# A change to a kernel

A Trainium2 kernel in raw Bass. Each change is traced through the code before it is run; then its result is given, and at the end why.

## The inputs

The reference program's inputs, by name, type and shape:

~~~text
L0_attn_x: float32 [1, 1024, 256]
L0_attn_Wq: float32 [16, 256, 16]
L0_attn_bq: float32 [16, 16]
L0_attn_Wk: float32 [16, 256, 16]
L0_attn_bk: float32 [16, 16]
L0_attn_Wv: float32 [16, 256, 16]
L0_attn_bv: float32 [16, 16]
L0_attn_Wo: float32 [256, 256]
L0_attn_bo: float32 [256]
L0_ffn_router_w: float32 [32, 256]
L0_ffn_router_b: float32 [32]
L0_ffn_gate_w: float32 [32, 192, 256]
L0_ffn_up_w: float32 [32, 192, 256]
L0_ffn_down_w: float32 [32, 256, 192]
L0_ffn_shared_gate_w: float32 [192, 256]
L0_ffn_shared_up_w: float32 [192, 256]
L0_ffn_shared_down_w: float32 [256, 192]
L1_attn_wq: float32 [256, 256]
L1_attn_wk: float32 [256, 256]
L1_attn_wv: float32 [256, 256]
L1_attn_wo: float32 [256, 256]
L1_ffn_w_norm: float32 [256]
L1_ffn_w_router: float32 [256, 32]
L1_ffn_w_gate: float32 [32, 256, 176]
L1_ffn_w_up: float32 [32, 256, 176]
L1_ffn_w_down: float32 [32, 176, 256]
L1_ffn_sw_gate: float32 [256, 704]
L1_ffn_sw_up: float32 [256, 704]
L1_ffn_sw_down: float32 [704, 256]
L1_ffn_w_shared_gate: float32 [256, 1]
~~~

## The kernel

This version passes the check below. Parts that the changes do not touch are left out, as marked.

~~~python
import numpy as np
import concourse.bass as bass
from concourse import mybir
from contextlib import ExitStack
F32 = mybir.dt.float32
BF16 = mybir.dt.bfloat16
I32 = mybir.dt.int32
U32 = mybir.dt.uint32
ALU = mybir.AluOpType
ACT = mybir.ActivationFunctionType
AX = mybir.AxisListType
P = 128
T = 1024
NT = T // P
D = 256
KD = D // P
H = 16
DH = D // H
HG = 4
NG = H // HG
CH = 512
NC = T // CH
TPC = CH // P
E = 32
K = 4
SCALE = DH ** -0.5
LN_EPS = 1e-5
RMS_EPS = 1e-6
BIG = 1.0e30
SKIP = float(1 << 20)
CAP = 128
PARTS = 3
Q_PARTS = (0, 0, 0, 1, 1, 1, 2)
K_PARTS = (0, 1, 2, 0, 1, 2, 0)
COPY_ORDER = (((0, 0), (0, 1), (1, 0), (0, 2), (1, 1), (1, 2)), ((0, 0), (1, 0), (0, 1), (1, 1), (0, 2), (1, 2)))
LIST_AFTER = (3, 7)
HM = H // KD
NPROD = 7
KQ = NPROD * DH
NSH = 2
KX = KQ + NSH
GP = HG * DH
INTER = (192, 176)
SHARED = (192, 704)
HALF = P // 2
FULL = 1
SFULL = tuple(w // P for w in SHARED)
UPC = 2 * FULL + 1
EW = KD * UPC * P + D
SHARED_AT = (0, NC * (SFULL[0] + 1))
TILES = (64, 32)
E0 = (0, TILES[0])
NR = (E, E + 1)
RING = 4
ROW_RING = 8
OUT_RING = 4
LAG = RING - 1
ROWS_EARLY = ROW_RING + 2 * LAG - 1
SPARE = 16
QUARTERS = 4
QT = NT // QUARTERS
R0 = (0, TILES[0] // ROW_RING)
SLOTS_AT = D
GATES_AT = D + K
W = D + 2 * K
def exp_steps():
    out = [(0, b) for b in range(TPC)]
    for b in range(TPC):
        out += [(1, b), (1, TPC + b)]
    return out
STEPS = exp_steps()
NSTEP = len(STEPS)
def max_units():
    units = []
    for i in range(NT):
        if i >= TPC:
            units += [(0, i, hh, 1, 0, CH) for hh in range(HG)]
        w = (i % TPC + 1) * P
        n = {1: 4, 2: 2, 3: 1, 4: 1}[w // P]
        units += [(1, i, hh, n, (i // TPC) * CH, w) for hh in range(0, HG, n)]
    return units
MAX_UNITS = max_units()
NMAX = len(MAX_UNITS)
CHUNK_UNITS = [sum(u[1] < TPC * (c + 1) for u in MAX_UNITS) for c in range(NC)]
RB = 3
PB = 3
OWN_RATE, NEXT_RATE = 5, (5, 4, 4, 4)
OWN_AHEAD, NEXT_AHEAD = 6, 10
LATE_K = {4: (6, 0), 7: (6, 1), 10: (7, 0), 13: (7, 1)}
ROWS_AT = (6, NSTEP - 2)
# ... lines 91 to 126 left out
SCHEDULE = schedule()
UNITS = [x for x in SCHEDULE if x[0] in ("max", "rows", "turn")]
UNIT_NO = {x: n for n, x in enumerate(UNITS)}
EMPTIED = [sum(y[0] != "rows" for y in UNITS[:n + 1]) for n in range(len(UNITS))]
ROWS_DONE = [sum(y[0] == "rows" for y in UNITS[:n + 1]) for n in range(len(UNITS))]
DIAGONAL = [b >= TPC * c for c, b in STEPS]
def masked_steps(st):
    g, s = divmod(st, NSTEP)
    return g * sum(DIAGONAL) + sum(DIAGONAL[:s + 1])
NORMS = (("attention0a", TPC), ("attention0b", TPC), ("output0", NT), ("experts0", TPC), ("sum0", NT),
         ("attention1", TPC), ("output1", NT), ("experts1", NT), ("sum1", NT))
SCALED = {name: n + 1 for n, (name, _) in enumerate(NORMS)}
NORMED = {name: sum(t for _, t in NORMS[:n]) for n, (name, _) in enumerate(NORMS)}
DVE_PARTS = ((0, 0), (0, 1))
POOL_PARTS = ((1, 0), (1, 1))
TURNS = tuple(f"{x}{L}" for L in range(2) for x in ("a", "y", "f"))
def shared_bank(L, i):
    return (6 if L == 1 and i < TPC else 0) + i % 2
def up_bank(L, u, x):
    return (0, 2, 3, 7)[u] + x * (1, 0, 3, 0)[u] if L == 0 else 2 * (u % 2) + x
def turned(tag):
    return KD * TURNS.index(tag)
class Chain:
    def __init__(self, eng, sem):
        self.eng, self.sem, self.n = eng, sem, 0
    def step(self, ins):
        self.n += 1
        ins.then_inc(self.sem, 1)
    def wait(self, back=0):
        self.eng.wait_ge(self.sem, self.n - back)
    def link(self, ins):
        self.step(ins)
        self.wait()
def build(nc, a, out):
    ctx = ExitStack()
    with ctx:
        sems = {}
        def S(name):
            if name not in sems:
                sems[name] = ctx.enter_context(nc.semaphore(name))
            return sems[name]
        def left(L, m, j, part):
            who, those = ("pool", POOL_PARTS) if (m, j) in POOL_PARTS else ("dve", DVE_PARTS)
            return S(f"left{part}_{who}"), len(those) * L + those.index((m, j)) + 1
        def max_rows(eng, L, g, c):
            for j in range(NSH):
                eng.dma_start(QA[KQ + j:KQ + j + 1, HG * g:HG * (g + 1), c * CH:(c + 1) * CH],
                              mT[HG * j:HG * (j + 1), c * CH:(c + 1) * CH]).then_inc(S(f"max_rows{L}_{c}"), 16)
        def take_part(eng, L, m, j, part):
            eng.wait_ge(S(f"parts_p{part}_{L}"), 2 * m + j + 1)
            q = qkf(m, j)
            eng.tensor_tensor(q if part == 1 else by_rows(part_of(m, j, 2)), q, by_rows(part_of(m, j, part - 1)),
                              ALU.subtract)\
               .then_inc(left(L, m, j, part)[0], 1)
        def sb(name, shape, dt=F32):
            return ctx.enter_context(nc.sbuf_tensor(name, shape, dt))
        token_rows = [nc.dram_tensor(f"token_rows{L}", (T, W), F32).ap() for L in range(2)]
        outs = [nc.dram_tensor(f"outs{L}", (K * T + SPARE * TILES[0], D), F32).ap() for L in range(2)]
        xres = sb("xres", [P, NT, D])
        xn = sb("xn", [P, NT, W])
        xT = sb("xT", [P, KD, T])
        hb = sb("hb", [P, NT, D])
        identf = sb("identf", [P, P])
        identb = sb("identb", [P, P], BF16)
        mask_q = sb("mask_q", [P, P], BF16)
        before = sb("before", [P, P], BF16)
        ones = sb("ones", [P, P], BF16)
        stats = sb("stats", [P, NT, 6])
        mv = sb("mv", [P, NT, 2])
# ... lines 196 to 208 left out
        V = sb("V", [P, NT, H, 32])
# ... lines 210 to 214 left out
        QA = sb("QA", [P, H, T], BF16)
        KA = sb("KA", [P, H, T], BF16)
        X = sb("X", [P, 10240])
        def by_rows(t):
            return t.rearrange("p (c n) -> p c n", n=D)
# ... lines 220 to 223 left out
        def qkf(m, j):
            return xn[:, TPC * j:TPC * (j + 1), 0:D] if m else qk_first[:, j, :, :]
        def part_of(m, j, part):
            return (parts_first[:, j, part, :], (parts_q, parts_k)[j][:, part, :])[m]
# ... lines 228 to 249 left out
        onehot = X[:, 8192:9216].rearrange("p (t k e) -> p t k e", t=NT, k=K)
        prod = X[:, 9216:10240].rearrange("p (t k e) -> p t k e", t=NT, k=K)
# ... lines 252 to 255 left out
        at_place = Vf[:, 0:2048].bitcast(BF16).rearrange("p (t k n) -> p t k n", t=NT, k=K)
        def token_parts(L):
            return Vf[:, 2048:2048 + NT * K * TILES[L]].bitcast(BF16)\
                .rearrange("p (t k a n) -> p t k a n", t=NT, k=K, a=2)
        in_tile = X[:, 9216:10240].bitcast(BF16).rearrange("p (t k n) -> p t k n", t=NT, k=K)
        empty = sb("empty", [P, D])
        own_first = sb("own_first", [P, ROW_RING])
# ... lines 263 to 283 left out
        picked = sb("picked", [P, NT, E], BF16)
# ... lines 285 to 302 left out
        ps = ctx.enter_context(nc.psum_tensor("ps", [P, 8, CH], F32))
        block = ctx.enter_context(nc.Block())
        @block.sync
        def _(sp):
# ... lines 307 to 310 left out
            def attention_weights(L):
                sp.dma_start(w_qkv[:, :, :, :], a[f"qkv{L}"].rearrange("a (k p) n -> p a k n", p=P))\
                  .then_inc(S(f"w_qkv{L}"), 16)
            def output_weights(L):
                sp.dma_start(w_o[:, :, :], a[f"wo{L}"].rearrange("(k p) n -> p k n", p=P)).then_inc(S(f"w_o{L}"), 16)
            def row_of(dst, name, sem):
                n = dst.shape[1]
                sp.dma_start(dst[:, :], a[name].rearrange("(o n) -> o n", o=1).broadcast_to([P, n])).then_inc(sem, 16)
            def expert_constants(L):
                n, f = (2 * SFULL[L] + 1) * P, SFULL[L]
                sp.dma_start(w_rt[:, :, 0:NR[L]], a[f"router{L}"].rearrange("(k p) n -> p k n", p=P))\
                  .then_inc(S(f"w_router{L}"), 16)
                sp.dma_start(w_sgu[:, :, 0:n], a[f"sgu{L}"]).then_inc(S(f"w_shared{L}"), 16)
                sp.dma_start(w_sdn[:, 0:f, :], a[f"sdn{L}"][0:f * P, :].rearrange("(c p) n -> p c n", p=P))\
                  .then_inc(S(f"w_shared{L}"), 16)
                sp.dma_start(w_sdn[0:SHARED[L] - f * P, f, :], a[f"sdn{L}"][f * P:SHARED[L], :])\
                  .then_inc(S(f"w_shared{L}"), 16)
            def zero_outs():
                for k in range(K):
                    sp.dma_start(outs[1][k * T:(k + 1) * T, :].rearrange("(t p) d -> p t d", p=P),
                                 empty[:, 0:D].rearrange("p (o d) -> p o d", o=1).broadcast_to([P, NT, D]))\
                      .then_inc(S("outs_zero"), 16)
            attention_weights(0)
            sp.dma_start(bias_qkv[:, :, :], a["bqkv"]).then_inc(S("bias_qkv"), 16)
            for L in range(2):
# ... lines 336 to 340 left out
                for x in range(NSH):
                    sp.dma_start(KA[KQ + x:KQ + x + 1, :, :], ones[:, :]).then_inc(S(f"k_ones{L}"), 16)
                for m in range(KD):
                    for e in range(2):
# ... lines 345 to 356 left out
                for g in range(NG):
                    for c in range(NC if g else 0):
                        sp.wait_ge(S(f"maxT{L}"), NC * g + c + 1)
                        max_rows(sp, L, g, c)
                        if g == 1 and c == 0:
                            output_weights(L)
                            if L == 0:
                                sp.dma_start(bias_o2[:, :, :], a["bo"].rearrange("(o a n) -> o a n", o=1, a=1)
                                             .broadcast_to([1, 2, D])).then_inc(S("bias_o"), 16)
                                row_of(b_rt, "router_b", S("bias_o"))
                                row_of(w_nm, "w_norm", S("bias_o"))
# ... lines 368 to 376 left out
                def expert_in(r, e):
                    sp.dma_start(w_ex[:, r, :], a[f"ex{L}"][bass.ds(e, 1)].rearrange("o p n -> (o p) n"))\
                      .then_inc(S(f"w_{r}"), 16)
                def rest_in(r, e):
                    at = HALF * (r % 2)
                    sp.dma_start(w_rest[at:at + HALF, r // 2, :], a[f"dn{L}"][bass.ds(e, 1)].rearrange("o p n -> (o p) n"))\
                      .then_inc(S(f"w_{r}"), 16)
                def expert_of(i):
                    return i if L == 1 else sp.value_load(texp_i[0:1, bass.ds(i, 1)], min_val=0, max_val=E - 1)
                def rows_out():
                    by_token = token_rows[L].rearrange("(t p) n -> p t n", p=P)
                    if L == 0:
                        sp.wait_ge(S("normed"), NORMED["experts0"] + TPC)
                        sp.wait_ge(S("normed_dve"), TPC)
                    else:
                        sp.wait_ge(S("xn_f1"), NT)
                    sp.dma_start(by_token[:, :, 0:D], xn[:, :, 0:D]).then_inc(S("rows_out"), 16)
                    sp.wait_ge(S(f"slot_no{L}"), 1)
                    sp.dma_start(by_token[:, :, D:W], xn[:, :, D:W]).then_inc(S("rows_out"), 16)
# ... lines 396 to 426 left out
        def _(pool):
# ... lines 428 to 464 left out
            for L in range(2):
# ... lines 466 to 470 left out
                else:
                    pool.wait_ge(*left(1, 0, 1, 2))
                    for j in range(2):
# ... lines 474 to 476 left out
                        ch.link(pool.tensor_tensor(by_rows(swapped_late[:, j, :]), by_rows(swapped_late[:, j, :]),
                                                   by_rows(sin_t[:, :]), ALU.mult))
                        pool.tensor_tensor(qkf(1, j), by_rows(cos_late), by_rows(swapped_late[:, j, :]), ALU.add)\
                            .then_inc(S("roped"), 1)
                        pool.wait_ge(S("roped"), 2 + j + 1)
# ... lines 482 to 489 left out
                    off = b * P - c * CH
                    block_p = probs[:, st % PB, :, off:off + P]
                    pool.wait_ge(S(f"exp{L}"), 2 * st + 2)
                    pool.affine_select(out=block_p, in_=block_p, compare_op=ALU.is_ge, fill=0.0, base=0,
                                       pattern=[[0, HG], [1, P]], channel_multiplier=-1).then_inc(S(f"masked{L}"), 1)
                pool.wait_ge(S(f"attn_proj{L}"), NT)
                f = SFULL[L]
                pool.memset(acts[HALF:P, f * T:(f + 1) * T], 0.0).then_inc(S("zero_rest"), 1)
                pool.memset(w_sdn[HALF:P, f, :], 0.0).then_inc(S("zero_rest"), 1)
                for x in range(2):
                    no = HALF * (1 - x)
                    pool.memset(eact[no:no + HALF, x::2, P:2 * P], 0.0).then_inc(S("zero_rest"), 1)
                def rows_in(i):
                    r = i % ROW_RING
                    if i >= ROW_RING:
                        pool.wait_ge(S("e_tr"), E0[L] + i - ROW_RING + 1)
                        pool.wait_ge(S("e_pick"), E0[L] + i - ROW_RING + 1)
                    pool.indirect_dma_start(
                        out=rows[:, r, :], out_offset=None, in_=token_rows[L],
                        in_offset=bass.IndirectOffsetOnAxis(ap=row_of_slot[L][:, i:i + 1], axis=0),
                        bounds_check=T - 1, oob_is_err=False).then_inc(S(f"rows_{r}"), 16)
                def rows_to_outs(i):
                    pool.wait_ge(S("e_sb"), E0[L] + i + 1)
                    pool.indirect_dma_start(
                        out=outs[L], out_offset=bass.IndirectOffsetOnAxis(ap=token[L][:, i:i + 1], axis=0),
                        in_=erows[:, i % OUT_RING, :], in_offset=None,
                        bounds_check=K * T + SPARE * TILES[0] - 1, oob_is_err=False).then_inc(S(f"written_{i % OUT_RING}"), 16)
                pool.wait_ge(S("tokens"), L + 1)
                pool.wait_ge(S("rows_out"), 32 * (L + 1))
                for i in range(ROWS_EARLY):
# ... lines 520 to 527 left out
        def _(pe):
            pe.wait_ge(S("consts"), 1)
            def turn_out(tag, n):
                return S("xT_act" if n == 0 else "xT_dve"), turned(tag) + KD
            def transposes(tag, src, ready):
                for n in range(NC):
                    pe.wait_ge(*ready[n])
                    for k in range(KD):
                        for i in range(TPC):
                            mm = pe.transpose(ps[:, KD * n + k, i * P:(i + 1) * P],
                                              src[:, TPC * n + i, k * P:(k + 1) * P], identf[:, :])
                        mm.then_inc(S("turned"), 1)
            for L in range(2):
# ... lines 541 to 544 left out
                def qk_product(u, k):
                    m, j, n = u // 4, u // 2 % 2, u % 2
                    if k == 0 and m == 0:
                        pe.wait_ge(*turn_out(f"a{L}", n))
                    elif k == 0:
                        pe.wait_ge(S(f"v_sb{L}"), 2 * (u - 4) + 2)
                    mm = pe.matmul(ps[:, 4 + u % 4, :], w_qkv[:, j, k, m * P:(m + 1) * P],
                                   xT[:, k, n * CH:(n + 1) * CH], start=(k == 0), stop=(k == KD - 1))
                    if k == KD - 1:
                        mm.then_inc(S(f"qk_ps{L}"), 1)
                def qk_unit(u):
                    for k in range(KD):
                        qk_product(u, k)
# ... lines 558 to 627 left out
                def seed_output(bank):
                    pe.matmul(ps[:, bank, :], ones_row[:, :], bias_o2[:, :, :], start=True, stop=False)
# ... lines 630 to 679 left out
                nsc = SFULL[L] + 1
                def shared_up(u, those=(0, 1)):
                    n, j = divmod(u, nsc)
                    if L == 1 and u >= 2:
                        pe.wait_ge(S(f"s_act{L}"), u - 1)
                    those = those if j < SFULL[L] else those[:1]
                    for x in those:
                        col = (x * SFULL[L] + j if j < SFULL[L] else 2 * SFULL[L]) * P
                        for k in range(KD):
                            mm = pe.matmul(ps[:, up_bank(L, u, x), :], w_sgu[:, k, col:col + P],
                                           xT[:, k, n * CH:(n + 1) * CH], start=(k == 0), stop=(k == KD - 1))
                    if those[-1] == 1 or j == SFULL[L]:
                        mm.then_inc(S("s_gu"), 1)
                if L == 0:
                    shared_up(0, (0,))
                else:
                    shared_up(0)
                    shared_up(1)
                pe.wait_ge(S(f"picked{L}"), NC)
                if L == 0:
                    for j in range(NT):
                        mm = pe.matmul(ps[0:E, 5, 0:1], picked[:, j, :], ones[:, 0:1], start=(j == 0), stop=(j == NT - 1))
                    mm.then_inc(S("counts"), 1)
                for i in range(NT):
                    for j in range(i + 1):
                        mm = pe.matmul(ps[:, 4, i * E:(i + 1) * E], (ones if j < i else before)[:, :],
                                       picked[:, j, :], start=(j == 0), stop=(j == i))
                mm.then_inc(S(f"ranks{L}"), 1)
                if L == 0:
                    pe.wait_ge(S("upto_n"), 1)
                    pe.matmul(ps[:, 5, E:2 * E], ones[0:E, :], upto_n[:, 0:E], start=True, stop=True)
                    pe.matmul(ps[0:E, 5, 2 * E:2 * E + 1], upto_n[:, E:2 * E], ones[0:E, 0:1], start=True, stop=True)\
                      .then_inc(S("begins"), 1)
                    shared_up(0, (1,))
                    pe.wait_ge(S("after_end"), 1)
                    pe.matmul(ps[0:1, 5, P:P + TILES[0]], ones[0:E, 0:1], after_end[:, :], start=True, stop=True)\
                      .then_inc(S("texp_ps"), 1)
                    shared_up(1)
                def list_tokens():
                    wide = 2 * TILES[L]
                    parts = token_parts(L)
                    for q in range(QUARTERS):
                        pe.wait_ge(S("token_hi"), NT * L + QT * (q + 1))
                        pe.wait_ge(S("listed"), 2 * QUARTERS * L + 2 * (q + 1))
                        for i in range(QT * q, QT * (q + 1)):
                            for k in range(K):
                                mm = pe.matmul(ps[:, 5, 2 * P:2 * P + wide], at_place[:, i, k, :],
                                               parts[:, i, k, :, :].rearrange("p a n -> p (a n)"),
                                               start=(i == 0 and k == 0), stop=(i == NT - 1 and k == K - 1))
                    mm.then_inc(S("token_ps"), 1)
                for u in range(2, nsc * NC):
                    shared_up(u)
                    if u == LIST_AFTER[L]:
                        list_tokens()
                actv = acts[:, 0:nsc * T].rearrange("p (c t) -> p c t", c=nsc)
                pe.wait_ge(S("zero_rest"), 4 * (L + 1))
                def shared_down(i):
                    pe.wait_ge(S(f"s_act{L}"), nsc * (i // TPC + 1))
                    if i >= 2:
                        pe.wait_ge(S("sh_sb"), NT * L + i - 1)
                    for j in range(nsc):
                        mm = pe.matmul(ps[:, shared_bank(L, i), 0:D], actv[:, j, i * P:(i + 1) * P], w_sdn[:, j, :],
                                       start=(j == 0), stop=(j == nsc - 1))
                    mm.then_inc(S("sh_down"), 1)
                for i in range(TPC):
                    shared_down(i)
                def e_transpose(blk, r, first):
                    i = blk * ROW_RING + r
                    pe.wait_ge(S(f"rows_{r}"), 16 * (R0[L] + blk + 1))
                    if not (first and r < 2):
                        pe.wait_ge(S("rowsT"), E0[L] + i - 1)
                    for k in range(KD):
                        mm = pe.transpose(ps[:, r % 2, k * P:(k + 1) * P], rows[:, r, k * P:(k + 1) * P], identf[:, :])
                    mm.then_inc(S("e_tr"), 1)
                def e_up(blk, r, first):
                    i = blk * ROW_RING + r
                    pe.wait_ge(S("rowsT"), E0[L] + i + 1)
                    pe.wait_ge(S(f"w_{r}"), 32 * (R0[L] + blk + 1))
                    if not (first and r < RING):
                        pe.wait_ge(S("e_act"), 2 * (E0[L] + i - RING + 1))
                    for m in range(UPC):
                        for k in range(KD):
                            col = (k * UPC + m) * P
                            mm = pe.matmul(ps[:, 2 + r % RING, m * P:(m + 1) * P], w_ex[:, r, col:col + P],
                                           rowsT[:, r % RING, k, :], start=(k == 0), stop=(k == KD - 1))
                    mm.then_inc(S("e_up"), 1)
                def e_down(blk, r, first):
                    i = blk * ROW_RING + r
                    pe.wait_ge(S("e_act"), 2 * (E0[L] + i) + 2)
                    if not (first and r < 2):
                        pe.wait_ge(S("e_sb"), E0[L] + i - 1)
                    pe.matmul(ps[:, 6 + r % 2, 0:D], eact[:, r % RING, 0:P], w_ex[:, r, KD * UPC * P:EW],
                              start=True, stop=False)
                    mm = pe.matmul(ps[:, 6 + r % 2, 0:D], eact[:, r % RING, P:2 * P], w_rest[:, r // 2, :],
                                   start=False, stop=True)
                    mm.then_inc(S("e_down"), 1)
                def e_block(blk, first, last):
                    for r in range(ROW_RING):
                        ahead, behind = r + LAG, r - LAG
                        if not (last and ahead >= ROW_RING):
                            e_transpose(blk + ahead // ROW_RING, ahead % ROW_RING, first and ahead < ROW_RING)
                        e_up(blk, r, first)
                        if not (first and behind < 0):
                            e_down(blk + behind // ROW_RING, behind % ROW_RING, first)
# ... lines 784 to 797 left out
        def _(act):
            for L in range(2):
                def xT_copy(tag):
                    for k in range(KD):
                        act.wait_ge(S("turned"), NC * turned(tag) + k + 1)
                        if tag == "y0":
                            ins = nc.scalar.activation(xT[:, k, 0:CH], ps[:, k, :], ACT.Identity,
                                                       bias=bias_qkv[:, 2, k:k + 1])
                        else:
                            ins = nc.scalar.activation(xT[:, k, 0:CH], ps[:, k, :], ACT.Copy)
                        ins.then_inc(S("xT_act"), 1)
                def norm(i, dst, src):
                    nc.scalar.activation(dst, src, ACT.Identity, bias=shift[:, i:i + 1], scale=rstd[:, i:i + 1])\
                      .then_inc(S("normed"), 1)
                if L == 1:
                    nc.scalar.activation(exp_of_one[:, :], ones[:, 0:1], ACT.Exp)
                    act.wait_ge(S("summed0"), NC)
                    nc.scalar.activation(V[:, :, :, DH + 1:].rearrange("p t h d -> p (t h) d"),
                                         empty[:, 0:1].rearrange("p (a b) -> p a b", a=1)
                                         .broadcast_to([P, NT * H, 32 - DH - 1]), ACT.Copy).then_inc(S("v_pad"), 1)
                    nc.scalar.activation(V[:, :, :, DH:DH + 1].rearrange("p t h d -> p (t h d)"), ones[:, 0:NT * H], ACT.Copy)\
                      .then_inc(S("v_pad"), 1)
# ... lines 820 to 826 left out
                def qk_out(u):
                    m, j, n = u // 4, u // 2 % 2, u % 2
                    act.wait_ge(S(f"qk_ps{L}"), u + 1)
                    dst = qkf(m, j)[:, 2 * n:2 * n + 2, :]
                    src = by_rows(ps[:, 4 + u % 4, :])
                    if L == 0:
                        ins = nc.scalar.activation(dst, src, ACT.Identity, bias=bias_qkv[:, j, m:m + 1])
                    else:
                        ins = nc.scalar.activation(dst, src, ACT.Copy)
                    ins.then_inc(S(f"qk_sb{L}"), 1)
                def split(m, j, part):
                    n = 2 * m + j
                    if part == 0 and L == 0:
                        act.wait_ge(S(f"qk_sb{L}"), (n + 1) * NC)
                    if part == 0 and L == 1:
                        act.wait_ge(S("roped"), n + 1)
                    if part == 1:
                        act.wait_ge(*left(L, m, j, 1))
                    nc.scalar.activation(by_rows(part_of(m, j, part)), qkf(m, j), ACT.Copy)\
                      .then_inc(S(f"parts_p{part + 1}_{L}"), 1)
                def v_out(q):
                    act.wait_ge(S(f"v_ps{L}"), 2 * q + 2)
                    for i in (2 * q, 2 * q + 1):
                        nc.scalar.activation(V[:, i, :, 0:DH],
                                             ps[:, 4 + q, i % 2 * D:(i % 2 + 1) * D].rearrange("p (h d) -> p h d", h=H),
                                             ACT.Copy).then_inc(S(f"v_sb{L}"), 1)
# ... lines 853 to 881 left out
                def exps(st, p):
                    c, b = STEPS[st % NSTEP]
                    off = max(0, b * P - c * CH)
                    act.wait_ge(S(f"sc{L}"), 2 * st + p + 1)
                    if p == 0 and st >= PB:
                        act.wait_ge(S(f"pv{L}"), st - PB + 1)
                    nc.scalar.activation(probs[:, st % PB, 2 * p:2 * p + 2, off:CH], ps[:, 4 + 2 * p:6 + 2 * p, off:CH],
                                         ACT.Exp, scale=SCALE).then_inc(S(f"exp{L}"), 1)
                def pv_copy(n):
                    g, c = divmod(n, NC)
                    act.wait_ge(S(f"pv{L}"), NSTEP * g + (TPC if c == 0 else NSTEP))
                    if n >= 2:
                        act.wait_ge(S(f"unit{L}"), UNIT_NO[("turn", n - 2)] + 1)
                    nc.scalar.activation(pv_sb[:, n % 2, :], ps[:, RB, :], ACT.Copy).then_inc(S(f"pv_sb{L}"), 1)
# ... lines 896 to 938 left out
                for u in range(nsc * NC):
                    if u == 2:
                        if L == 0:
                            act.wait_ge(S("in_tile"), 1)
                        for i in range(NT):
                            for k in range(K):
# ... lines 945 to 956 left out
                def shared_out(tiles):
                    for i in tiles:
                        act.wait_ge(S("sh_down"), i + 1)
                        nc.scalar.activation(shout[:, i, :], ps[:, shared_bank(L, i), 0:D], ACT.Copy)\
                            .then_inc(S("sh_sb"), 1)
                if L == 0:
                    shared_out(range(TPC))
                def e_tile(blk, r, first):
                    i = blk * RING + r
                    act.wait_ge(S("e_tr"), E0[L] + i + 1)
                    if not first:
                        act.wait_ge(S("e_up"), E0[L] + i - RING + 1)
                    nc.scalar.activation(rowsT[:, r, :, :].rearrange("p k n -> p (k n)"),
                                         ps[:, r % 2, 0:D], ACT.Copy).then_inc(S("rowsT"), 1)
                def e_silu(blk, r, first):
                    i = blk * RING + r
                    act.wait_ge(S("e_up"), E0[L] + i + 1)
                    if not first:
                        act.wait_ge(S("e_act"), 2 * (E0[L] + i - RING + 1))
                    nc.scalar.activation(esilu[:, r, 0:P], ps[:, 2 + r, 0:P], ACT.Silu).then_inc(S("e_silu"), 1)
                    nc.scalar.activation(esilu[HALF:HALF + erest, r, P:2 * P], ps[0:erest, 2 + r, 2 * P:3 * P],
                                         ACT.Silu).then_inc(S("e_silu"), 1)
                def e_block(blk, first, last):
                    for r in range(RING):
                        ahead = r + LAG
                        if not (last and ahead >= RING):
                            e_tile(blk + ahead // RING, ahead % RING, first and ahead < RING)
                        e_silu(blk, r, first)
# ... lines 985 to 996 left out
        def _(dve):
            ch = Chain(dve, S("dve_own"))
            v = nc.vector
            def inv_sqrt(dst, src, eps, t0, t1):
                y, half, sq, big = (t[:, t0:t1] for t in (dst, rs_half, rs_sq, rs_big))
                ch.step(v.tensor_scalar(sq, src, eps, None, ALU.add))
# ... lines 1003 to 1011 left out
                ch.link(v.scalar_tensor_tensor(y, sq, 1.5, y, ALU.add, ALU.mult))
            def scales(t0, t1):
                ch.wait()
                for i in range(t0, t1):
                    ch.step(v.bn_aggr(mv[:, i, :], stats[:, i, :]))
                ch.wait()
                inv_sqrt(rstd, mv[:, t0:t1, 1], LN_EPS, t0, t1)
                v.scalar_tensor_tensor(shift[:, t0:t1], mv[:, t0:t1, 0], -1.0, rstd[:, t0:t1], ALU.mult, ALU.mult)\
                 .then_inc(S("scaled"), 1)
# ... lines 1021 to 1035 left out
            def norm_second_half():
                for i in range(TPC, NT):
                    v.tensor_scalar(xn[:, i, 0:D], xres[:, i, :], mv[:, i, 0:1], rstd[:, i:i + 1],
                                    ALU.subtract, ALU.mult).then_inc(S("normed_dve"), 1)
            def xT_copy(tag):
                for k in range(KD):
                    dve.wait_ge(S("turned"), NC * turned(tag) + KD + k + 1)
                    if tag == "y0":
                        dve.wait_ge(S("bias_qkv"), 16)
                        ins = v.tensor_scalar(xT[:, k, CH:T], ps[:, KD + k, :], bias_qkv[:, 2, k:k + 1], None, ALU.add)
                    else:
                        ins = v.tensor_copy(xT[:, k, CH:T], ps[:, KD + k, :])
                    ins.then_inc(S("xT_dve"), 1)
            halves = (list(range(0, TPC)), list(range(TPC, NT)))
            for L in range(2):
# ... lines 1051 to 1058 left out
                def turn_pairs(j, m):
                    swap = [x ^ HG for x in range(32)]
                    return v.stream_shuffle(by_rows((swapped_late if m else swapped)[:, j, :]), qkf(m, j), swap)
                if L == 1:
                    dve.wait_ge(S("rope"), 32)
                    for j in range(2):
# ... lines 1065 to 1070 left out
                        ch.link(v.tensor_tensor(by_rows(by_cos[:, j, :]), q, by_rows(cos_t[:, :]), ALU.mult))
                        v.tensor_tensor(q, by_rows(by_cos[:, j, :]), by_sin, ALU.add).then_inc(S("roped"), 1)
                if L == 0:
                    take_part(dve, 0, 0, 0, 1)
# ... lines 1075 to 1077 left out
                def turn_later(j):
                    dve.wait_ge(S("qk_sb1"), (2 + j + 1) * NC)
                    turn_pairs(j, 1).then_inc(S("swapped"), 1)
# ... lines 1081 to 1134 left out
                for n, tiles in enumerate(halves):
                    t0, t1 = tiles[0], tiles[-1] + 1
                    dve.wait_ge(S(f"logits_ps{L}"), n + 1)
                    lps = ps[:, 4 + n, 0:TPC * NR[L]].rearrange("p (t e) -> p t e", t=TPC)
                    if L == 0:
                        ch.link(v.tensor_tensor(
                            lg[:, t0:t1, 0:E], lps,
                            b_rt[:, :].rearrange("p (o e) -> p o e", o=1).broadcast_to([P, TPC, E]), ALU.add))
                    else:
                        ch.link(v.tensor_copy(lg[:, t0:t1, :], lps))
                    for i in tiles:
                        ch.step(v.max(top[:, i, :], lg[:, i, 0:E]))
                    ch.wait()
                    for i in tiles:
                        ch.step(v.max_index(tix[:, i, :], top[:, i, :], lg[:, i, 0:E]))
                    if n == NC - 1:
                        v.tensor_tensor(gate[:, :, :], top[:, :, 0:K], top[:, :, 0:1].broadcast_to([P, NT, K]),
                                        ALU.subtract).then_inc(S(f"less_top{L}"), 1)
                    ch.wait()
                    ch.link(v.tensor_copy(tixf[:, t0:t1, :], tix[:, t0:t1, 0:K]))
                    ch.link(v.tensor_tensor(
                        onehot[:, t0:t1],
                        iota_e[:, :].rearrange("p (a b e) -> p a b e", a=1, b=1).broadcast_to([P, TPC, K, E]),
                        tixf[:, t0:t1, :].rearrange("p t (k o) -> p t k o", o=1).broadcast_to([P, TPC, K, E]),
                        ALU.is_equal))
                    with nc.allow_low_precision(reason="zeros and ones"):
                        v.tensor_reduce(picked[:, t0:t1, :], onehot[:, t0:t1].rearrange("p t k e -> p t e k"), AX.X,
                                        ALU.add).then_inc(S(f"picked{L}"), 1)
                srest, erest = SHARED[L] - SFULL[L] * P, HALF
                nsc = SFULL[L] + 1
                actv = acts[:, 0:nsc * T].rearrange("p (c t) -> p c t", c=nsc)
                def shared_mult(u):
                    n, j = divmod(u, nsc)
                    dve.wait_ge(S("s_silu"), SHARED_AT[L] + u + 1)
                    if j < SFULL[L]:
                        ins = v.tensor_tensor(actv[:, j, n * CH:(n + 1) * CH], ps[:, up_bank(L, u, 1), :],
                                              ssilu[:, u % 2, :], ALU.mult)
                    else:
                        up = slice(HALF, HALF + srest)
                        ins = v.tensor_tensor(actv[0:srest, j, n * CH:(n + 1) * CH], ps[up, up_bank(L, u, 0), :],
                                              ssilu[up, u % 2, :], ALU.mult)
                    ins.then_inc(S(f"s_act{L}"), 1)
                if L == 0:
                    dve.wait_ge(S("counts"), 1)
                    ch.link(v.tensor_copy(cnt[:, :], ps[0:E, 5, 0:1]))
                    ch.link(v.tensor_scalar(levels[:, :], lev[0:E, :], cnt[:, 0:1], None, ALU.is_lt))
                    ch.link(v.tensor_reduce(ntile[:, :], levels[:, :], AX.X, ALU.add))
                    v.tensor_scalar(upto_n[:, :], upto[:, :, :].rearrange("p a e -> p (a e)"), ntile[:, 0:1], None,
                                    ALU.mult).then_inc(S("upto_n"), 1)
                else:
                    v.tensor_tensor(gall[:, :, :], lg[:, :, 0:E], top[:, :, 0:1].broadcast_to([P, NT, E]),
                                    ALU.subtract).then_inc(S("less_top1"), 1)
                dve.wait_ge(S(f"gate_exp{L}"), 1 + L)
                ch.link(v.tensor_reduce(gsum[:, :], gate[:, :, :] if L == 0 else gall[:, :, :], AX.X, ALU.add))
                ch.link(v.reciprocal(gsum[:, :], gsum[:, :]))
                if L == 0:
                    ch.link(v.tensor_scalar(gsum[:, :], gsum[:, :], 1.8, None, ALU.mult))
                ch.link(v.tensor_tensor(xn[:, :, GATES_AT:W], gate[:, :, :],
                                        gsum[:, :].rearrange("p (t o) -> p t o", o=1).broadcast_to([P, NT, K]), ALU.mult))
                if L == 1:
                    dve.wait_ge(S("sgate"), 1)
                    ch.link(v.tensor_scalar(sgate[:, :], sgate[:, :], 1.0, 0.5, ALU.add, ALU.mult))
                    shared_mult(0)
                    shared_mult(1)
                dve.wait_ge(S(f"ranks{L}"), 1)
                rank = ps[:, 4, 0:NT * E].rearrange("p (t e) -> p t e", t=NT)
                if L == 0:
                    dve.wait_ge(S("begins"), 1)
                    ch.step(v.tensor_scalar(tbeg[:, :], ps[:, 5, E:2 * E], float(P), None, ALU.mult))
                    ch.link(v.tensor_copy(tend[:, :], ps[0:E, 5, 2 * E:2 * E + 1]))
                    v.tensor_scalar(after_end[:, :], iota_t[0:E, :], tend[:, 0:1], None, ALU.is_ge)\
                     .then_inc(S("after_end"), 1)
                    ins = v.tensor_tensor(dest[:, :, :], rank,
                                          tbeg[:, :].rearrange("p (o e) -> p o e", o=1).broadcast_to([P, NT, E]), ALU.add)
                else:
                    ch.step(v.tensor_scalar(dest[:, :, :], rank, CAP - 0.5, SKIP, ALU.is_gt, ALU.mult))
                    ch.link(v.tensor_scalar(tbeg[:, :], iota_e[:, :], float(CAP), None, ALU.mult))
                    ch.link(v.tensor_tensor(dest[:, :, :], dest[:, :, :], rank, ALU.add))
                    ins = v.tensor_tensor(dest[:, :, :], dest[:, :, :],
                                          tbeg[:, :].rearrange("p (o e) -> p o e", o=1).broadcast_to([P, NT, E]), ALU.add)
                ins.then_inc(S("dest_done"), 1)
                dve.wait_ge(S("dest_done"), L + 1)
                ch.link(v.tensor_tensor(prod[:, :, :, :], onehot[:, :, :, :],
                                        dest[:, :, :].rearrange("p t (o e) -> p t o e", o=1)
                                        .broadcast_to([P, NT, K, E]), ALU.mult))
                ch.link(v.tensor_reduce(slot[:, :, :], prod[:, :, :, :], AX.X, ALU.add))
                v.tensor_copy(xn[:, :, SLOTS_AT:GATES_AT], slot[:, :, :]).then_inc(S(f"slot_no{L}"), 1)
                parts = token_parts(L)
                def token_lo(q):
                    those = slice(QT * q, QT * (q + 1))
                    v.tensor_scalar(parts[:, those, :, 1, :], (in_tile if L == 0 else onehot)[:, those, :, :],
                                    own_first[:, 0:1], None, ALU.mult).then_inc(S("listed"), 1)
                def at_places(q):
                    those = slice(QT * q, QT * (q + 1))
                    v.tensor_tensor(at_place[:, those, :, :],
                                    iota_p[:, :].rearrange("p (a b n) -> p a b n", a=1, b=1).broadcast_to([P, QT, K, P]),
                                    place[:, those, :].rearrange("p t (k o) -> p t k o", o=1)
                                    .broadcast_to([P, QT, K, P]), ALU.is_equal).then_inc(S("listed"), 1)
                def tokens():
                    n = TILES[L]
                    less, fill, token_row = token_less[:, 0:n], filler[:, 0:n], token_rows_i[:, 0:n]
                    dve.wait_ge(S("token_ps"), L + 1)
                    ch.link(v.tensor_copy(fill, ps[:, 5, 2 * P + n:2 * P + 2 * n]))
                    ch.link(v.tensor_tensor(less, ps[:, 5, 2 * P:2 * P + n], fill, ALU.add))
                    ch.link(v.scalar_tensor_tensor(fill, less, 0.0, spare_row[:, 0:n], ALU.is_equal, ALU.mult))
                    ch.link(v.scalar_tensor_tensor(token[L][:, :], less, float(K * T), fill, ALU.add, ALU.add))
                    ch.step(v.tensor_scalar(token_row, token[L][:, :], T - 1, None, ALU.bitwise_and))
                    ch.link(v.tensor_scalar(fill, less, 0.0, row_limit[:, 0:1], ALU.is_equal, ALU.mult))
                    v.tensor_tensor(row_of_slot[L][:, :], token_row, fill, ALU.add).then_inc(S("tokens"), 1)
                if L == 0:
                    dve.wait_ge(S("texp_ps"), 1)
                    v.tensor_scalar(texp_i[:, :], ps[0:1, 5, P:P + TILES[0]], float(E - 1), None, ALU.min)\
                     .then_inc(S("tile_expert"), 1)
                    ch.link(v.tensor_copy(slot_i, slot[:, :, :]))
                    ch.step(v.tensor_scalar(place_i, slot_i, P - 1, None, ALU.bitwise_and))
                    ch.link(v.tensor_scalar(tile_i, slot_i, 7, None, ALU.arith_shift_right))
                    ch.step(v.tensor_copy(place, place_i))
                    ch.link(v.tensor_copy(tile_no, tile_i))
                    v.tensor_tensor(in_tile, iota_t[:, :].rearrange("p (a b n) -> p a b n", a=1, b=1)
                                    .broadcast_to([P, NT, K, TILES[0]]),
                                    tile_no.rearrange("p t (k o) -> p t k o", o=1).broadcast_to([P, NT, K, TILES[0]]),
                                    ALU.is_equal).then_inc(S("in_tile"), 1)
                    dve.wait_ge(S("in_tile"), 1)
                    for q in range(QUARTERS):
                        token_lo(q)
                        at_places(q)
                    shared_mult(0)
                    shared_mult(1)
                    tokens()
                    shared_mult(2)
                    shared_mult(3)
                else:
                    ch.link(v.scalar_tensor_tensor(place, tixf[:, :, :], float(-CAP), slot[:, :, :],
                                                   ALU.mult, ALU.add))
                    for u in range(2, nsc * NC):
                        if u - 2 < QUARTERS:
                            token_lo(u - 2)
                            at_places(u - 2)
                        shared_mult(u)
                        if u == LIST_AFTER[1] + 1:
                            tokens()
                    def gated(tiles):
                        for i in tiles:
                            dve.wait_ge(S("sh_down"), NT + i + 1)
                            v.scalar_tensor_tensor(shout[:, i, :], ps[:, shared_bank(L, i), 0:D], sgate[:, i:i + 1], hb[:, i, :],
                                                   ALU.mult, ALU.add).then_inc(S("sh_sb"), 1)
                    gated(range(TPC))
                ch.link(v.tensor_copy(own[:, :], own_first[:, :]))
                def e_pick(blk, r):
                    dve.wait_ge(S(f"rows_{r}"), 16 * (R0[L] + blk + 1))
                    v.scalar_tensor_tensor(mine[:, r, :], rows[:, r, SLOTS_AT:GATES_AT], own[:, r:r + 1],
                                           rows[:, r, GATES_AT:W], ALU.is_equal, ALU.mult).then_inc(S("e_pick"), 1)
                def e_gate(blk, r):
                    i = blk * ROW_RING + r
                    dve.wait_ge(S("e_pick"), E0[L] + i + 1)
                    v.tensor_reduce(egate[:, r:r + 1], mine[:, r, :], AX.X, ALU.add)\
                     .then_inc(S("e_gate"), 1)
                def e_mult(blk, r, first):
                    i = blk * ROW_RING + r
                    dve.wait_ge(S("e_silu"), 2 * (E0[L] + i) + 2)
                    if not (first and r < RING):
                        dve.wait_ge(S("e_down"), E0[L] + i - RING + 1)
                    bank = 2 + r % RING
                    v.tensor_tensor(eact[:, r % RING, 0:P], ps[:, bank, P:2 * P], esilu[:, r % RING, 0:P], ALU.mult)\
                     .then_inc(S("e_act"), 1)
                    up = slice(HALF, HALF + erest)
                    at = HALF * (r % 2)
                    v.tensor_tensor(eact[at:at + erest, r % RING, P:2 * P], ps[up, bank, 2 * P:3 * P],
                                    esilu[up, r % RING, P:2 * P], ALU.mult).then_inc(S("e_act"), 1)
                def e_out(blk, r, first):
                    i = blk * ROW_RING + r
                    dve.wait_ge(S("e_down"), E0[L] + i + 1)
                    dve.wait_ge(S("e_gate"), E0[L] + i + 1)
                    if not (first and r < OUT_RING):
                        dve.wait_ge(S(f"written_{r % OUT_RING}"),
                                    16 * (E0[L] // OUT_RING + ROW_RING // OUT_RING * blk + r // OUT_RING))
                    v.tensor_scalar(erows[:, r % OUT_RING, :], ps[:, 6 + r % 2, 0:D], egate[:, r:r + 1], None,
                                    ALU.mult).then_inc(S("e_sb"), 1)
                def e_block(blk, first, last):
                    for r in range(ROW_RING):
# ... lines 1315 to 1318 left out
                        if not last and ahead == ROW_RING - 1:
                            dve.wait_ge(S("e_pick"), E0[L] + blk * ROW_RING + ROW_RING)
                            v.tensor_scalar(own[:, :], own[:, :], float(ROW_RING * P), None, ALU.add).then_inc(S("own"), 1)
                            dve.wait_ge(S("own"), L * (TILES[0] // ROW_RING - 1) + blk + 1)
                        e_gate(blk, r)
# ... lines 1324 to 1353 left out
def kernel(**inputs):
# ... lines 1355 to 1359 left out
    def by_four(w):
        s = w.shape[:-1]
        return np.swapaxes(w.reshape(s + (NG, HG, DH)), -1, -2).reshape(s + (D,))
# ... lines 1363 to 1374 left out
    def up(gate, upw):
        n = gate.shape[-1] // P * P
        fill = [(0, 0)] * (gate.ndim - 1) + [(0, HALF - (gate.shape[-1] - n))]
        both = np.concatenate([gate[..., :n], upw[..., :n], np.pad(gate[..., n:], fill), np.pad(upw[..., n:], fill)],
                              axis=-1)
        return np.swapaxes(both.reshape(both.shape[:-2] + (KD, P, both.shape[-1])), -3, -2)
    def expert(gate, upw, down):
        return np.concatenate([up(gate, upw).reshape(E, P, -1), down[:, :P]], axis=-1)
# ... lines 1383 to 1395 left out
    d["cos"] = np.tile(np.repeat(np.cos(ang).T, HG, axis=0), (2, 1)).astype(np.float32)
    d["sin"] = np.tile(np.repeat((np.sin(ang) * sign).T, HG, axis=0), (2, 1)).astype(np.float32)
    nc = bacc.Bacc("TRN2", target_bir_lowering=False, num_devices=1)
    arrays, args = {}, {}
    for name, x in d.items():
        x = np.ascontiguousarray(x)
        arrays[f"in_{name}"] = x
        args[name] = nc.dram_tensor(f"in_{name}", x.shape, mybir.dt.from_np(x.dtype), kind="ExternalInput").ap()
    out = nc.dram_tensor("out_x", (T, D), F32, kind="ExternalOutput").ap()
# ... lines 1405 to 1408 left out
~~~

## The check

Each version is built for the chip and then run in the instruction-level simulator with its race detector on. The run must end, and the outputs must be finite and agree with the reference within bounds. A version can fail by a data race, a semaphore race, a deadlock, NaN or inf, wrong values, a read of memory that it has not written, or a refusal by the build. The simulator fills memory that was never written with NaN and refuses most reads of bytes that still belong to an earlier tile.

## Change 1, to the kernel above

~~~diff
--- before.py
+++ after.py
@@ -178,6 +178,9 @@
             eng.tensor_tensor(q if part == 1 else by_rows(part_of(m, j, 2)), q, by_rows(part_of(m, j, part - 1)),
                               ALU.subtract)\
                .then_inc(left(L, m, j, part)[0], 1)
+        def count_picks(eng, ch, t0, t1):
+            ch.link(eng.tensor_tensor(prod[:, t0:t1, 0:2, :], onehot[:, t0:t1, 0:2, :], onehot[:, t0:t1, 2:4, :], ALU.add))
+            return eng.tensor_tensor(picked[:, t0:t1, :], prod[:, t0:t1, 0, :], prod[:, t0:t1, 1, :], ALU.add)
         def sb(name, shape, dt=F32):
             return ctx.enter_context(nc.sbuf_tensor(name, shape, dt))
         token_rows = [nc.dram_tensor(f"token_rows{L}", (T, W), F32).ap() for L in range(2)]
@@ -499,6 +502,19 @@
                 for x in range(2):
                     no = HALF * (1 - x)
                     pool.memset(eact[no:no + HALF, x::2, P:2 * P], 0.0).then_inc(S("zero_rest"), 1)
+                pool.wait_ge(S("zero_rest"), 4 * (L + 1))
+                pool.wait_ge(S(f"onehot{L}"), 1)
+                count_picks(pool, ch, 0, TPC).then_inc(S(f"picked{L}"), 1)
+                pool.wait_ge(*((S("in_tile"), 1) if L == 0 else (S("onehot1"), 2)))
+                for q in range(QUARTERS):
+                    those = slice(QT * q, QT * (q + 1))
+                    if q == 0:
+                        pool.wait_ge(S(f"picked{L}"), NC)
+                    else:
+                        pool.wait_ge(S("token_lo"), QUARTERS * L + q)
+                    pool.tensor_tensor(token_parts(L)[:, those, :, 1, :], (in_tile if L == 0 else onehot)[:, those, :, :],
+                                       own_first[:, 0:1].rearrange("p (a b c) -> p a b c", a=1, b=1)
+                                       .broadcast_to([P, QT, K, TILES[L]]), ALU.mult).then_inc(S("token_lo"), 1)
                 def rows_in(i):
                     r = i % ROW_RING
                     if i >= ROW_RING:
@@ -720,7 +736,8 @@
                     parts = token_parts(L)
                     for q in range(QUARTERS):
                         pe.wait_ge(S("token_hi"), NT * L + QT * (q + 1))
-                        pe.wait_ge(S("listed"), 2 * QUARTERS * L + 2 * (q + 1))
+                        pe.wait_ge(S("token_lo"), QUARTERS * L + q + 1)
+                        pe.wait_ge(S("at_place"), QUARTERS * L + q + 1)
                         for i in range(QT * q, QT * (q + 1)):
                             for k in range(K):
                                 mm = pe.matmul(ps[:, 5, 2 * P:2 * P + wide], at_place[:, i, k, :],
@@ -1152,14 +1169,14 @@
                                         ALU.subtract).then_inc(S(f"less_top{L}"), 1)
                     ch.wait()
                     ch.link(v.tensor_copy(tixf[:, t0:t1, :], tix[:, t0:t1, 0:K]))
-                    ch.link(v.tensor_tensor(
+                    v.tensor_tensor(
                         onehot[:, t0:t1],
                         iota_e[:, :].rearrange("p (a b e) -> p a b e", a=1, b=1).broadcast_to([P, TPC, K, E]),
                         tixf[:, t0:t1, :].rearrange("p t (k o) -> p t k o", o=1).broadcast_to([P, TPC, K, E]),
-                        ALU.is_equal))
-                    with nc.allow_low_precision(reason="zeros and ones"):
-                        v.tensor_reduce(picked[:, t0:t1, :], onehot[:, t0:t1].rearrange("p t k e -> p t e k"), AX.X,
-                                        ALU.add).then_inc(S(f"picked{L}"), 1)
+                        ALU.is_equal).then_inc(S(f"onehot{L}"), 1)
+                    if n == 1:
+                        dve.wait_ge(S(f"onehot{L}"), 2)
+                        count_picks(v, ch, t0, t1).then_inc(S(f"picked{L}"), 1)
                 srest, erest = SHARED[L] - SFULL[L] * P, HALF
                 nsc = SFULL[L] + 1
                 actv = acts[:, 0:nsc * T].rearrange("p (c t) -> p c t", c=nsc)
@@ -1214,22 +1231,18 @@
                                           tbeg[:, :].rearrange("p (o e) -> p o e", o=1).broadcast_to([P, NT, E]), ALU.add)
                 ins.then_inc(S("dest_done"), 1)
                 dve.wait_ge(S("dest_done"), L + 1)
+                dve.wait_ge(S(f"picked{L}"), NC)
                 ch.link(v.tensor_tensor(prod[:, :, :, :], onehot[:, :, :, :],
                                         dest[:, :, :].rearrange("p t (o e) -> p t o e", o=1)
                                         .broadcast_to([P, NT, K, E]), ALU.mult))
                 ch.link(v.tensor_reduce(slot[:, :, :], prod[:, :, :, :], AX.X, ALU.add))
                 v.tensor_copy(xn[:, :, SLOTS_AT:GATES_AT], slot[:, :, :]).then_inc(S(f"slot_no{L}"), 1)
-                parts = token_parts(L)
-                def token_lo(q):
-                    those = slice(QT * q, QT * (q + 1))
-                    v.tensor_scalar(parts[:, those, :, 1, :], (in_tile if L == 0 else onehot)[:, those, :, :],
-                                    own_first[:, 0:1], None, ALU.mult).then_inc(S("listed"), 1)
                 def at_places(q):
                     those = slice(QT * q, QT * (q + 1))
                     v.tensor_tensor(at_place[:, those, :, :],
                                     iota_p[:, :].rearrange("p (a b n) -> p a b n", a=1, b=1).broadcast_to([P, QT, K, P]),
                                     place[:, those, :].rearrange("p t (k o) -> p t k o", o=1)
-                                    .broadcast_to([P, QT, K, P]), ALU.is_equal).then_inc(S("listed"), 1)
+                                    .broadcast_to([P, QT, K, P]), ALU.is_equal).then_inc(S("at_place"), 1)
                 def tokens():
                     n = TILES[L]
                     less, fill, token_row = token_less[:, 0:n], filler[:, 0:n], token_rows_i[:, 0:n]
@@ -1256,11 +1269,10 @@
                                     ALU.is_equal).then_inc(S("in_tile"), 1)
                     dve.wait_ge(S("in_tile"), 1)
                     for q in range(QUARTERS):
-                        token_lo(q)
                         at_places(q)
                     shared_mult(0)
+                    tokens()
                     shared_mult(1)
-                    tokens()
                     shared_mult(2)
                     shared_mult(3)
                 else:
@@ -1268,7 +1280,6 @@
                                                    ALU.mult, ALU.add))
                     for u in range(2, nsc * NC):
                         if u - 2 < QUARTERS:
-                            token_lo(u - 2)
                             at_places(u - 2)
                         shared_mult(u)
                         if u == LIST_AFTER[1] + 1:
~~~

### Trace

1. The diff in order.
 - `count_picks`: new helper; writes `prod[:, t0:t1, 0:2, :]`, then `picked[:, t0:t1, :]`, reading `onehot`.
 - Pool: waits `zero_rest`, then `onehot{L}`; runs `count_picks` for tiles 0..3, increments `picked{L}`; waits `in_tile` (L=0) or `onehot1` at 2; four `token_parts` products incrementing `token_lo`.
 - PE `list_tokens`: the wait on `listed` becomes two, `token_lo` and `at_place`.
 - DVE halves loop: the one-hot increments `onehot{L}` instead of a link; the reduce goes; for n == 1 DVE waits 2 and runs `count_picks` on tiles 4..7.
 - DVE before `prod`: wait `picked{L}` at NC; `token_lo` and `parts` removed; `at_places` increments `at_place`.
 - DVE L=0 tail: `tokens()` moves ahead of `shared_mult(1)`. L=1 tail: the `token_lo(u - 2)` call goes.

2. Values of `count_picks`. K = 4, so slices 0:2 and 2:4 add to two rows, then those two add: the same sum over k as the old reduce. Shapes are [P,4,2,32], then [P,4,32]. Entries are 0 or 1 and the four picks of a token are distinct, so bf16 holds the result exactly. Does bf16 output without `allow_low_precision` matter? The removed guard wrapped a `tensor_reduce`; `take_part` already has a plain `tensor_tensor` subtract write a bf16 part. Nothing printed refuses the elementwise form.

3. Read-after-write inside `count_picks`. `ch.link` increments the chain and waits on the same engine before the second op. On Pool the Trainium skill's GPSIMD page asks for such a wait only where cores cross partitions, and both ops keep their partitions; the link supplies the wait in any case. On DVE the Trainium skill, in its VectorE page, says the drain does not make a same-engine read safe; the link supplies the semaphore. Closed.

4. The removed link after the one-hot. In trip n=0 the DVE issues `onehot[:, 0:4]` and goes on to n=1 with `lg`, `top`, `tix` and `tixf` of tiles 4..7. `tixf` was linked before the one-hot that reads it. In n=1 the DVE waits `onehot{L}` at 2 before reading tiles 4..7. Pool waits for 1: could the n=1 increment meet it first? Both increments come from DVE, which is strict FIFO, and n=1 waits on its chain several times after the first one-hot. The value 1 means tiles 0..3.

5. `picked{L}` now has two incrementing engines. Can either alone meet a wait? Every printed wait is for NC = 2, and each engine adds exactly one, so the total needs both. PE's counts and ranks wait for 2. In L=1 Pool overwrites `picked[:, 0:4]`, last read by PE's L=0 ranks; Pool has passed `attn_proj1` at NT, from the same PE queue afterwards. Closed.

6. `prod` is shared between engines. Pool uses tiles 0..3 and DVE tiles 4..7, at X[9216:9728] and X[9728:10240]. The later full `prod` write by DVE overwrites both. Is Pool's read finished? The new `dve.wait_ge(S(f"picked{L}"), NC)` stands directly before it and covers DVE's own second op too. Then `in_tile`, on the same bytes, is written after the linked reduce into `slot`. For L=1, among the earlier users were L=0 readers of `in_tile`: ACT (before `token_hi`) and Pool (before `token_lo`), both waited on by PE before `attn_proj1`. Any further alias of X in the omitted definitions cannot be checked from the print.

7. `token_lo` on Pool. For L=0 the wait `in_tile` ≥ 1 precedes reading; for L=1 `onehot1` ≥ 2 precedes q=1..3 reading tiles 2..7, and q=0. The output slice `token_parts(L)[:, those, :, 1, :]` is [P,2,4,64] or [P,2,4,32]; `onehot` has E = 32, so it matches. `own_first[:, 0:1]` becomes [P,1,1,1] and broadcasts. All operands are SBUF, so Pool may take them. DVE's `tensor_scalar` form had the same product, at most 127, exact in bf16. `own_first` is a constant whose writer is left out.

8. Could these writes hit live V bytes? Vf[2048:4096] in L=0, Vf[2048:3072] in L=1. Attention products reading V precede `attn_proj{L}` on PE, and Pool waited for that at NT. ACT's `token_hi` writes the a=0 half; Pool writes a=1: disjoint bytes. PE of L=0 `list_tokens` finishes before `token_ps`, well before V is refilled in L=1, which waits `summed0`. Closed.

9. PE counts. `token_lo`: L=0 waits 1,2,3,4; L=1 waits 5..8. Pool adds one per q, each q≥1 waiting `QUARTERS * L + q`: 1,2,3 then 5,6,7, so completions are serial across the cores. `at_place` gets one per `at_places` from DVE: 4 per layer, in FIFO order. No wait is short. Bank 5 also holds `texp` read by DVE; that read precedes `at_places` on the same queue, so PE's first list matmul follows it.

10. Does Pool's earlier blocking close a cycle? L=0: Pool needs `onehot0` and DVE's picks; PE needs `picked0`; DVE needs PE's `counts`, `ranks0`, `begins`, `texp_ps`; then DVE gives `in_tile`; then Pool gives `token_lo`; then PE lists. None of Pool's first steps needs a later one. L=1: PE runs `shared_up(0)` and `(1)`, waits `picked1`; Pool needs only `attn_proj1`, its memsets, `onehot1` and `picked1`. The chain is one-way.

11. `tokens()` ahead of `shared_mult(1)` in L=0. It waits `token_ps` = 1, after PE's `shared_up(3)`. In L=0 `shared_up` waits on no `s_act`, since that wait is under `L == 1`. ACT makes `token_hi` at u == 2, after SiLU of units 0 and 1 and before SiLU of unit 2; two `ssilu` slots hold units 0 and 1. So `token_ps` does not depend on `shared_mult(1)` as printed; ACT's lines 945-956 are left out.

12. PSUM after that move. Unit 1 sits in bank 2. Expert `e_up` of r=0 writes bank 2 only after PE's `shared_down`, which waits `s_act0` ≥ 2, including unit 1. Units 2 and 3 are read by DVE from banks 6 and 7; `e_down` waits `e_act`, issued by DVE after `shared_mult(3)`. Bank 5 is reused at r=3 after rows, hence after `tokens()`.

13. ACT's `onehot` read in L=1, formerly behind the link: ACT's SiLU and gate work follows `less_top1`, whose second increment is issued by DVE after its `onehot1` wait. Any ACT use of the removed `listed` name would be in omitted lines; none is printed.

14. Forecast: no fault is found in the printed lines. The riskiest new access is Pool's `prod` use beside DVE's later full write, closed by `dve.wait_ge(S(f"picked{L}"), NC)`. The remaining doubt is an unseen alias in X or a builder rule, so a pass is expected.

Verdict before the run: it passes the check (chance of passing: 82 in 100).

### Result

The version passed the check. It also gave the right result on a Trainium2 chip.

## Why change 1 passed

A near version failed with a data race:

~~~text
RaceCondition: Serialization hazard (Pool instruction with Q7 core 0 writing SBUF partitions 64-79 then Pool instruction with Q7 core 4 writing SBUF partitions 64-79): the earlier instruction is Pool instruction #71 and engine Pool is only synchronized with Pool instructions through #68 when the current instruction issues; two Q7 cores both reading, or both writing, the same 16 SBUF partitions at the same time can corrupt data and hang the Pool engine (seen on trn2 hardware). Make the Pool engine wait for the earlier instruction's completion before it issues the current one.
Earlier instruction:
[cut]
~~~

From that version to this one:

~~~diff
--- before.py
+++ after.py
@@ -503,4 +503,5 @@
                     no = HALF * (1 - x)
                     pool.memset(eact[no:no + HALF, x::2, P:2 * P], 0.0).then_inc(S("zero_rest"), 1)
+                pool.wait_ge(S("zero_rest"), 4 * (L + 1))
                 pool.wait_ge(S(f"onehot{L}"), 1)
                 count_picks(pool, ch, 0, TPC).then_inc(S(f"picked{L}"), 1)
~~~

The easiest place to break is Pool's first `count_picks` write, which follows four memsets on the same engine. Three of these start at partition 64: `acts[HALF:P, ...]`, `w_sdn[HALF:P, f, :]` and, for x = 0, `eact[no:no + HALF, ...]` with `no` = 64. Counted from the start partition, core 0 serves partitions 64-79 there. `count_picks` starts at partition 0 over 128 partitions, so core 4 serves 64-79.

The rule is the message's: two Q7 cores both writing the same 16 partitions must be separated by a wait on the earlier completion. The Trainium skill's GPSIMD page supports it, saying consecutive Pool instructions are no barrier between cores.

The line that holds is `pool.wait_ge(S("zero_rest"), 4 * (L + 1))`. Each layer's four memsets add one each, so 4 and then 8 mean that all have completed. The near version differs by that line alone, and its message names core 0 then core 4 on 64-79, with Pool synchronized only through #68. Instruction #71 is likely the x = 0 `eact` memset. The wait on `onehot{L}` comes from DVE and does not cover the memsets.

The later Pool products all start at partition 0, so each core keeps its own partitions. DVE's full `prod` write is ordered by `dve.wait_ge(S(f"picked{L}"), NC)`.

The trace in hindsight. The forecast was right, but no step tested the place where the near version broke. Step 1 listed the `zero_rest` wait and step 3 stated the condition, "only where cores cross partitions", yet checked it only inside `count_picks`, not against the memsets before it.

Step 14 misplaces the risk: "The riskiest new access is Pool's `prod` use beside DVE's later full write". The near version broke elsewhere, at Pool's first write after memsets starting at 64, which the `zero_rest` wait closes.

The other counts hold: `token_lo` 1 to 4 and 5 to 8, `picked{L}` 2, `prod` halves at 9216 and 9728.

Steps 8, 11 and 13 rest on left-out ACT lines, step 7 on the left-out writer of `own_first`, step 6 on unseen aliases. The pass settles them for this run, as well as the low-precision doubt in step 2.

To carry over. When work over all 128 partitions is added on Pool after Pool instructions that start at partition 64, count the Q7 cores from each start partition and check that Pool waits for the earlier completions before the first new one.
